# A change to a kernel

A Trainium2 kernel in raw Bass. Each change is traced through the code before it is run; then its result is given, and at the end why.

## The inputs

From the reference program:

~~~python
kernel_name = 'mk_sandwich_d1_jaxref_r4_2e5e98'
~~~

The reference program's inputs, by name, type and shape:

~~~text
L0_attn_hidden: float32 [8, 512, 256]
L0_attn_norm1_w: float32 [256]
L0_attn_norm2_w: float32 [256]
L0_attn_g_wq: float32 [256, 256]
L0_attn_g_kv_down: float32 [256, 64]
L0_attn_g_k_up: float32 [64, 64]
L0_attn_g_v_up: float32 [64, 64]
L0_attn_g_wo: float32 [256, 256]
L0_attn_l_wq: float32 [256, 256]
L0_attn_l_wk: float32 [256, 64]
L0_attn_l_wv: float32 [256, 64]
L0_attn_l_wo: float32 [256, 256]
L0_ffn_gate_w: float32 [256, 8]
L0_ffn_w1: float32 [8, 256, 1024]
L0_ffn_w2: float32 [8, 1024, 256]
L0_ffn_w3: float32 [8, 256, 1024]
~~~

## The kernel

This version passes the check below. Parts that the changes do not touch are left out, as marked.

~~~python
from contextlib import ExitStack
import concourse.bass as bass
from concourse import mybir
import numpy as np
F32 = mybir.dt.float32
F32R = mybir.dt.float32r
BF16 = mybir.dt.bfloat16
U32 = mybir.dt.uint32
I32 = mybir.dt.int32
ALU = mybir.AluOpType
ACT = mybir.ActivationFunctionType
AX = mybir.AxisListType
P = 128
B, S, D = 8, 512, 256
H, KVH, HD, LAT = 16, 4, 16, 64
WIN = 64
E, F = 8, 1024
TT = S // P
DH = D // P
# ... lines 20 to 22 left out
NTOK = B * S
MT = 256
REG = NTOK + MT
NTILES = 2 * NTOK // MT + E - 1
UNROLL = 3
SPARE = UNROLL + 1
ROWS = E * REG + SPARE * MT
# ... lines 30 to 34 left out
for _name, _n in (("ident", P), ("before", P), ("ones", P), ("mask0", P), ("mask1", P + WIN),
                  ("cos0", TT * HD), ("sin0", TT * HD), ("cos1", TT * HD), ("sin1", TT * HD),
                  ("expert", E), ("region", E), ("tile", NTILES + 2)):
# ... lines 38 to 51 left out
    return g * TT + CHUNKS[l][c][0]
def order(l, b):
    if l == 0:
        return 0 if isinstance(b, int) and b == 0 else 2 * b - 1
    return 2 * B - 1 if isinstance(b, int) and b == B - 1 else 2 * b + 2
def first_chunk(l, b):
    if l == 0:
        return 0 if isinstance(b, int) and b == 0 else (b - 1) * sum(NCH) + NCH[0]
# ... lines 60 to 65 stand in the diff
        self.base, self.n = b * per_batch, 0
    def did(self, ins):
        ins.then_inc(self.sem, 1)
        self.n += 1
        assert self.n <= self.per_batch
        return ins
    def settle(self):
        self.eng.wait_ge(self.sem, self.base + self.n)
    def end(self):
        assert self.n == self.per_batch, (self.n, self.per_batch)
def spread(ap, dims):
    return bass.AP(ap.tensor, ap.offset, [list(ap.ap[0])] + dims)
def attend(nc, A, dram):
    with ExitStack() as ctx:
        def sb(name, shape, dt=F32):
            return ctx.enter_context(nc.sbuf_tensor(name, shape, dt))
        def pb(name, shape, dt=F32):
            return ctx.enter_context(nc.psum_tensor(name, shape, dt))
        def sem(name):
            return ctx.enter_context(nc.semaphore(name))
        const, eps_ln, eps_rms = A["const"], A["eps_ln"], A["eps_rms"]
        counts, slot_f, top2 = A["counts"], A["slot_f"], A["top2"]
        def K(name, rows=P):
            at, n = CONST[name]
            return const[0:rows, at:at + n]
        ident = K("ident")
# ... lines 92 to 96 left out
        W = [sb(f"W{l}", [P, DH, NPROJ]) for l in range(2)]
        WO = [sb(f"WO{l}", [P, KVH // 2, D]) for l in range(2)]
        gate = sb("gate", [P, DH, E])
        normw = sb("normw", [P, 2, DH])
        down = sb("down", [P, DH, LAT])
        up = sb("up", [LAT, 2 * KVH * HD])
        downT = sb("downT", [LAT, DH, P])
        Xin = sb("Xin", [P, TT, D])
        Hs = sb("Hs", [P, 4 * TT * D])
        xn = sb("xn", [P, TT, D])
        xT = sb("xT", [P, DH, S])
# ... lines 108 to 132 left out
        Ff = sb("Ff", [P, TT, D])
        FT = sb("FT", [P, DH, S])
# ... lines 135 to 184 left out
        scored, exped = sem("scored"), sem("exped")
        pv_done = sem("pv_done")
        op_read, sums_inv, scaled, ot_done = sem("op_read"), sem("sums_inv"), sem("scaled"), sem("ot_done")
        wo_done = [sem(f"wo_done{l}") for l in two]
        resid = [sem(f"resid{l}") for l in two]
        xres_in = sem("xres_in")
        tail_v = sem("tail_v")
        var2_ready, ln2_done, rstd2_ready = sem("var2_ready"), sem("ln2_done"), sem("rstd2_ready")
# ... lines 193 to 199 stand in the diff
        def alone(eng, passed):
            eng.sem_inc(passed, 1)
        def program(eng, half, finish_only_wo):
            half(att=None, prep=(0, 0), wo=None, tail=None, prev=None)
            half(att=(0, 0), prep=(0, 1), wo=None, tail=None, prev=None)
            finish_only_wo(0, 0)
            half(att=(0, 1), prep=(1, 0), wo=None, tail=None, prev=0)
            half(att=(1, 0), prep=(0, 2), wo=(0, 1), tail=None, prev=0)
            with eng.Fori(2, B - 1) as i:
                half(att=(0, i), prep=(1, i - 1), wo=(1, i - 2), tail=None, prev=1)
                half(att=(1, i - 1), prep=(0, i + 1), wo=(0, i), tail=i - 2, prev=0)
            half(att=(0, B - 1), prep=(1, B - 2), wo=(1, B - 3), tail=None, prev=1)
            finish_only_wo(0, B - 1)
            half(att=(1, B - 2), prep=(1, B - 1), wo=None, tail=B - 3, prev=0)
            finish_only_wo(1, B - 2)
            half(att=(1, B - 1), prep=None, wo=None, tail=B - 2, prev=1)
            finish_only_wo(1, B - 1)
            half(att=None, prep=None, wo=None, tail=B - 1, prev=None)
        def va(l, b):
            own = isinstance(b, int) and b == (B - 1 if l else 0)
            return VA_own[l] if own else VA[l]
        def hs(b, t0=0, n=TT):
            return Hs[:, bass.ds((b % 4) * (TT * D) + t0 * D, n * D)]
# ... lines 223 to 228 left out
        def _(sp):
            sp.dma_start(const[:, :], dram["const"]).then_inc(A["const_in"], 16)
            for l, w in enumerate(("norm1_w", "norm2_w")):
                sp.dma_start(normw[:, l, :], dram[w].rearrange("(a p) -> p a", p=P),
                             allow_slow_non_contiguous=True).then_inc(nw_in, 16)
            sp.dma_start(down[:, :, :], dram["g_kv_down"].rearrange("(a p) n -> p a n", p=P)).then_inc(ups_in, 16)
            sp.dma_start(up[:, 0:KVH * HD], dram["g_k_up"]).then_inc(ups_in, 16)
            sp.dma_start(up[:, KVH * HD:], dram["g_v_up"]).then_inc(ups_in, 16)
            sp.dma_start(W[0][:, :, 0:D], dram["g_wq"].rearrange("(a p) n -> p a n", p=P)).then_inc(wts_in, 16)
            for w, at in (("l_wq", 0), ("l_wk", D), ("l_wv", NQK)):
                v = dram[w].rearrange("(a p) n -> p a n", p=P)
                sp.dma_start(W[1][:, :, at:at + v.shape[2]], v).then_inc(wts_in, 16)
            sp.dma_start(gate[:, :, :], dram["gate_w"].rearrange("(a p) n -> p a n", p=P)).then_inc(wts_in, 16)
            for l, w in enumerate(("g_wo", "l_wo")):
                v = dram[w].rearrange("(m two h d) n -> h two d m n", two=2, h=HPG, d=HD)
# ... lines 244 to 247 left out
            def load_x(b):
                sp.dma_start(Xin[:, :, :], dram["x"][bass.ds(b * S, S), :].rearrange("(t p) n -> p t n", p=P)
                             ).then_inc(x_in, 16)
            def half(att, prep, wo, tail, prev):
                if prep is not None:
                    l, b = prep
                    if l == 1 and not (isinstance(b, int) and b + 2 >= B):
                        sp.wait_ge(x_used, b + 2)
                        load_x(b + 2)
                    elif l == 0 and isinstance(b, int) and b < 2:
# ... lines 258 to 260 left out
                if tail is not None:
                    sp.wait_ge(x1_out, tail * 16 + 1)
                    sp.wait_ge(f_ready, tail + 1)
                    sp.dma_start(Xres[:, :, :], dram["x"][bass.ds(tail * S, S), :].rearrange("(t p) n -> p t n", p=P)
                                 ).then_inc(xres_in, 16)
                    sp.wait_ge(x1_ready, tail + 1)
                    sp.dma_start(dram["x1"][bass.ds(tail * S, S), :].rearrange("(t p) n -> p t n", p=P),
                                 Xres[:, :, :]).then_inc(x1_out, 16)
                if prep is not None:
                    l, b = prep
                    if not (isinstance(b, int) and b == 0):
# ... lines 272 to 283 left out
                    if not (isinstance(b, int) and b == 0):
                        sp.wait_ge(exped, first_chunk(l, b - 1) + NCH[l])
                    for g in range(KVH):
                        row = 64 * (g % 2)
                        q = q_stack[l][g]
                        sp.dma_start(QS[l][row:row + 64, g // 2, :].bitcast(F32),
                                     bass.AP(q.tensor, q.offset, [[0, 2], [HPG * S, 2 * HD], [1, HPG * S]])
                                     ).then_inc(stacked[l][g], 16)
                        for part in range(2):
                            k = k_stack[l][part, HD * g:HD * (g + 1)]
                            sp.dma_start(KS[l][row + 32 * part:row + 32 * part + 32, g, :].bitcast(F32),
                                         bass.AP(k.tensor, k.offset, [[0, 2], [S, HD], [1, S]])
# ... lines 296 to 301 stand in the diff
            for l in two:
                nc.gpsimd.memset(VA_own[l][:, :, :, :], 1.0).then_inc(setup_g, 1)
                nc.gpsimd.memset(VA[l][:, :, :, :], 1.0).then_inc(setup_g, 1)
                nc.gpsimd.memset(KS[l][:, :, :].bitcast(F32), 0.0).then_inc(setup_g, 1)
            def half(att, prep, wo, tail, prev):
                if prep is not None:
                    l, b = prep
                    for t in range(TT):
                        pool.wait_ge(roped[l], 4 * b + t + 1)
                        nc.gpsimd.tensor_tensor(R[:, t, :], R[:, t, :], T2[:, t % 2, :], ALU.add
                                                ).then_inc(rot_ready[l], 1)
                if tail is not None:
                    pool.wait_ge(slots_ready, tail + 1)
                    alone(pool, passed_g)
                    for t in range(TT):
                        for k in range(2):
                            c = 2 * t + k
# ... lines 319 to 326 stand in the diff
        def _(pe):
            mm, tr = nc.tensor.matmul, nc.tensor.transpose
            pe.wait_ge(A["const_in"], 16)
            pe.wait_ge(ups_in, 48)
            for a in range(DH):
                tr(PR[a][0:LAT, 0:P], down[:, a, :], ident).then_inc(setup_pe, 1)
            pe.wait_ge(setup_v, 1)
            for a in range(DH):
                mm(PR[2][:, P * a:P * (a + 1)], downT[:, a, :], up[:, :], start=True, stop=True
                   ).then_inc(setup_pe, 1)
            def score_unit(l, b, u, chunk0):
# ... lines 338 to 343 left out
                for n, (_, h0, nh, per) in chunks_of(l, u):
                    if not (isinstance(chunk0, int) and chunk0 + n < 2):
                        pe.wait_ge(exped, chunk0 + n - 1)
                    sc = SC[n % 2]
                    for j in range(0, nh, per):
                        out = spread(sc[:, 512 * (j // per):512 * (j // per) + 1], [[w, per], [1, w]])
                        q = QS[l][:, g // 2, (h0 + j) * S + kt * P:(h0 + j) * S + kt * P + 1]
                        mm(out, KS[l][:, g, kt * P:(kt + 1) * P], spread(q, [[S, per], [1, w]]),
                           start=True, stop=False)
                        out = spread(sc[:, 512 * (j // per):512 * (j // per) + 1], [[w, per], [1, mw]])
                        last = mm(out, ident_b[:, :], spread(mask_b[l][:, 0:1], [[0, per], [1, mw]]),
                                  start=False, stop=True)
                    last.then_inc(scored, 1)
            def pv_unit(l, b, a, u, chunk0):
# ... lines 358 to 361 left out
                if kt == 0 and not (isinstance(a, int) and a == 0 and g == 0):
                    pe.wait_ge(op_read, 4 * a + g)
                if kt == 0 and l == 1:
                    mm(OP[:, :], zeros_b[:, :], spread(ones_b[:, 0:1], [[0, S]]), start=True, stop=False)
# ... lines 366 to 373 left out
            def project_out(l, b, u):
                pe.wait_ge(ot_done, 2 * (order(l, b) + 1))
                if l == 0 and not (isinstance(b, int) and b < 2):
                    pe.wait_ge(resid[1], 2 * (b - 1))
                if l == 1:
                    pe.wait_ge(resid[0], 2 * min(b + 2, B) if isinstance(b, int) else 2 * (b + 2))
                for j in range(2):
                    for m in range(KVH // 2):
                        last = mm(PR[u][:, D * j:D * (j + 1)], OT[l][:, m, (2 * u + j) * P:(2 * u + j + 1) * P],
                                  WO[l][:, m, :], start=(m == 0), stop=(m == KVH // 2 - 1))
                last.then_inc(wo_done[l], 1)
            def half(att, prep, wo, tail, prev):
# ... lines 386 to 458 left out
            def finish(l, b):
                if b == 0:
                    pe.wait_ge(lo_done[0], 3 * 2)
                else:
                    pe.wait_ge(lo_done[1], 3 * (B - 1 if l == 0 else B))
# ... lines 464 to 467 left out
        def _(act):
            act.wait_ge(A["eps_set"], 2)
# ... lines 470 to 487 left out
            def half(att, prep, wo, tail, prev):
                at = places(att)
                for u in range(UNITS):
# ... lines 491 to 493 left out
                    if prep is not None:
# ... lines 495 to 519 left out
                        if u == at["parts"]:
                            if l == 1 and isinstance(b, int) and b == B - 1:
                                act.wait_ge(unstacked[1], UNSTACK * b)
                            elif l == 1:
                                act.wait_ge(unstacked[0], UNSTACK * min(b + 2, B) if isinstance(b, int) else UNSTACK * (b + 2))
# ... lines 525 to 534 left out
                    if tail is not None:
# ... lines 536 to 539 left out
                        if u == at["f_turn"][0]:
                            act.wait_ge(ft_psum, 2 * tail + 1)
# ... lines 542 to 544 left out
        def _(dve):
            v = nc.vector
            v.memset(eps_ln[:, :], EPS_LN).then_inc(A["eps_set"], 1)
            v.memset(eps_rms[:, :], EPS_RMS).then_inc(A["eps_set"], 1)
            dve.wait_ge(A["const_in"], 16)
# ... lines 550 to 553 left out
            dve.wait_ge(setup_pe, DH)
# ... lines 555 to 558 left out
            dve.wait_ge(setup_pe, 2 * DH)
# ... lines 560 to 566 left out
            def norm_stats(l, b, s):
# ... lines 568 to 585 left out
                else:
                    s.did(v.tensor_tensor(vv[:, :], mv[:, :, 0], mv[:, :, 0], ALU.mult))
                    s.settle()
                    v.tensor_tensor(vv[:, :], vv[:, :], mv[:, :, 1], ALU.add).then_inc(var_ready[1], 1)
            def layer_norm_h(b, s):
# ... lines 591 to 599 left out
                dve.sem_inc(x_used, 1)
                dve.sem_inc(var_ready[0], 1)
            def rms_x(l, b, s):
# ... lines 603 to 607 left out
                dve.sem_inc(xn_ready[l], 1)
# ... lines 609 to 631 left out
            def low_parts(l, b):
                if l == 1 and isinstance(b, int) and b == B - 1:
                    dve.wait_ge(unstacked[1], UNSTACK * b)
                elif l == 1:
                    dve.wait_ge(unstacked[0], UNSTACK * min(b + 2, B) if isinstance(b, int) else UNSTACK * (b + 2))
# ... lines 637 to 641 left out
                for n in range(3):
# ... lines 643 to 645 left out
                    v.tensor_tensor(o, i, h.bitcast(F32), ALU.subtract).then_inc(lo_done[l], 1)
            def normalise(l, a, g):
# ... lines 648 to 659 left out
                v.tensor_tensor(filled, blocks[:, :, 0:HD], spread(inv[:, 0:1], [[1, S // 32], [0, HD]]),
                                ALU.mult).then_inc(scaled, 1)
# ... lines 662 to 664 left out
            def residual(l, b, u):
                dve.wait_ge(wo_done[l], 2 * b + u + 1)
                h = hs(b, 2 * u, 2)
                v.tensor_tensor(h, h, PR[u][:, :], ALU.add).then_inc(resid[l], 1)
# ... lines 669 to 682 left out
            def tail_2(b, s):
                dve.wait_ge(rstd2_ready, 2 * b + 1)
                dve.wait_ge(xres_in, 16 * (b + 1))
                dve.wait_ge(f_free, b + 1)
# ... lines 687 to 693 left out
                dve.sem_inc(x1_ready, 1)
# ... lines 695 to 704 left out
            def tail_5(b, s):
# ... lines 706 to 723 left out
                    last = v.tensor_tensor(oh[:, k, :, :], spread(K("expert"), [[0, TT], [1, E]]),
                                           spread(ixf[:, 0, k:k + 1], [[2, TT], [0, E]]), ALU.is_equal)
                s.did(last)
                s.settle()
                v.tensor_tensor(ohb[:, :, :], oh[:, 0, :, :], oh[:, 1, :, :], ALU.add).then_inc(picks_ready, 1)
            def tail_6(b, s):
# ... lines 730 to 734 left out
                for k in range(2):
                    last = v.tensor_tensor(oh[:, k, :, :], oh[:, k, :, :], pos[:, :, :], ALU.mult)
                s.did(last)
                s.settle()
                rows = slot_f[:, bass.ds(b * (2 * TT), 2 * TT)].rearrange("p (t k) -> p t k", k=2)
                for k in range(2):
                    last = v.tensor_reduce(rows[:, :, k], oh[:, k, :, :], AX.X, ALU.add)
# ... lines 742 to 744 left out
                v.tensor_copy(slot_u[:, :], slot_f[:, bass.ds(b * (2 * TT), 2 * TT)]).then_inc(slots_ready, 1)
            def half(att, prep, wo, tail, prev):
# ... lines 747 to 753 left out
                if tail is not None:
                    ts = Steps(dve, tail_v, TAIL, tail)
                for u in range(UNITS):
# ... lines 757 to 773 left out
                    if tail is not None:
                        if u == at["stats"][0]:
                            tail_1(tail, ts)
                        if u == at["stats"][2]:
                            tail_2(tail, ts)
                        if u == at["stats"][4]:
                            tail_3(tail, ts)
                        if u == at["f_turn"][1]:
                            tail_4(tail, ts)
                        if u == at["logits"]:
                            tail_5(tail, ts)
                    if wo is not None and u in at["out"]:
                        residual(*wo, at["out"].index(u))
                    if tail is not None and u == at["ranks"]:
                        tail_6(tail, ts)
                        ts.end()
                if att is not None:
                    normalise(la, a, KVH - 1)
            def finish(l, b):
                for u in range(2):
                    residual(l, b, u)
# ... lines 795 to 803 stand in the diff
            return ctx.enter_context(nc.sbuf_tensor(name, shape, dt))
        def pb(name, shape, dt=F32):
            return ctx.enter_context(nc.psum_tensor(name, shape, dt))
        def sem(name):
            return ctx.enter_context(nc.semaphore(name))
        const, counts, slot_f = A["const"], A["counts"], A["slot_f"]
        def K(name):
            at, n = CONST[name]
            return const[:, at:at + n]
        ident = K("ident")
        NT1 = NTILES + 2
        cnt_i = sb("cnt_i", [P, E], I32)
# ... lines 816 to 821 stand in the diff
        first_f = sb("first_f", [P, NT1])
        row_f = sb("row_f", [P, NT1])
        row_i = sb("row_i", [P, NT1], I32)
        expert_i = sb("expert_i", [P, NT1], I32)
        fresh_f = sb("fresh_f", [P, NT1])
        fresh_i = sb("fresh_i", [P, NT1], I32)
        live_f = sb("live_f", [P, NT1])
        live_i = sb("live_i", [P, NT1], I32)
        round_f = sb("round_f", [P, 1])
        round_i = sb("round_i", [P, 1], I32)
        pad_f = sb("pad_f", [P, E])
        pad_i = sb("pad_i", [P, E], I32)
        NSLOT = 2 * TT * B
# ... lines 835 to 842 stand in the diff
        xg = sb("xg", [P, UNROLL, MT // P, D])
        hx, lx = sb("hx", [P, UNROLL, DH, MT], F32R), sb("lx", [P, UNROLL, DH, MT], F32R)
        gate_s = sb("gate_s", [P, RING, MT])
        prod = sb("prod", [P, RING, MT])
        hh, lh = sb("hh", [P, RING, MT], F32R), sb("lh", [P, RING, MT], F32R)
        ys = sb("ysb", [P, UNROLL, MT // P, D])
        HB = [pb(f"HB{n}", [P, 2 * MT]) for n in range(RING)]
        XB = pb("XB", [P, DH * MT])
        YB = [pb(f"YB{n}", [P, MT // P, D]) for n in range(UNROLL)]
        table_v, table_ready = sem("table_v"), sem("table_ready")
# ... lines 853 to 859 stand in the diff
        l2_done, y_read = sem("l2_done"), sem("y_read")
        passed = sem("epassed")
        block = ctx.enter_context(nc.Block())
        def tiles(eng, tile):
            for s in range(UNROLL):
                tile(s, 0, s)
            with eng.Fori(1, SURE) as r:
                for s in range(UNROLL):
                    tile(r * UNROLL + s, r, s)
            with eng.Fori(SURE, NTILES // UNROLL) as r:
                live = eng.value_load(live_i[0:1, bass.ds(r * UNROLL, 1)], min_val=0, max_val=1)
                with eng.If(live):
                    for s in range(UNROLL):
                        tile(r * UNROLL + s, r, s)
# ... lines 874 to 882 stand in the diff
            with eng.Else():
                otherwise()
        def quarter(q):
            c, n = slice(HP * q, HP * (q + 1)), slice(HP // P * q, HP // P * (q + 1))
            return ((raw1[:, :, c], hi1[:, :, c], lo1[:, :, c]), (raw3[:, :, c], hi3[:, :, c], lo3[:, :, c]),
# ... lines 888 to 919 stand in the diff
                sp.sem_inc(passed, 1)
                at = sp.value_load(row_i[0:1, bass.ds(j, 1)], min_val=0, max_val=ROWS - MT)
                sp.dma_start(xg[:, s, :, :], dram["xs"][bass.ds(at, MT), :].rearrange("(m p) n -> p m n", p=P)
                             ).then_inc(x_in[s], 16)
            def store_y(j, r, s):
# ... lines 925 to 932 stand in the diff
                ahead = (s + 2) % UNROLL
                load_x(j + 2, r if s == 0 else r + 1, ahead)
                load_weights(j + 1)
                if not (isinstance(j, int) and j == 0):
                    store_y(j - 1, r if s else r - 1, (s - 1) % UNROLL)
            j, r = tiles(sp, tile)
            store_y(j, r, UNROLL - 1)
            for s in range(UNROLL):
                sp.wait_ge(y_out[s], 16 * (r + 1))
# ... lines 942 to 948 stand in the diff
            nc.gpsimd.memset(zeros[:, :, :], 0.0).then_inc(table_v, 1)
        @block.tensor
        def _(pe):
            mm = nc.tensor.matmul
            def turn_x(j, r, s):
                pe.wait_ge(x_in[s], 16 * (r + 1))
                if not (isinstance(j, int) and j == 0):
                    pe.wait_ge(x_lo, j)
                for m in range(MT // P):
                    for a in range(DH):
                        last = nc.tensor.transpose(XB[:, a * MT + m * P:a * MT + (m + 1) * P],
                                                   xg[:, s, m, a * P:(a + 1) * P], ident)
                last.then_inc(x_psum, 1)
            def first(j, s, f):
                n, k, c = FC * j + f, f % RING, slice(f * P, (f + 1) * P)
                if f % 2 == 0:
                    pe.wait_ge(w_lo, NQ * j + f // 2 + 1)
                if f == 0:
                    pe.wait_ge(x_lo, j + 1)
                if not (isinstance(n, int) and n < RING):
                    pe.wait_ge(gated, n - RING + 1)
                for i, (hi, lo) in enumerate(((hi1, lo1), (hi3, lo3))):
                    out = HB[k][:, i * MT:(i + 1) * MT]
                    for a in range(DH):
                        for p, (w, x) in enumerate(((hi, hx), (hi, lx), (lo, hx))):
                            last = mm(out, w[:, a, c], x[:, s, a, :], start=(a == 0 and p == 0),
                                      stop=(a == DH - 1 and p == 2))
                last.then_inc(h_psum, 1)
            def second(j, s, f):
                n, k = FC * j + f, f % RING
                pe.wait_ge(h_lo, n + 1)
                for m in range(MT // P):
                    for p, (h, w) in enumerate(((hh, hi2), (hh, lo2), (lh, hi2))):
                        last = mm(YB[s][:, m, :], h[:, k, m * P:(m + 1) * P], w[:, f, :],
                                  start=(f == 0 and m == 0 and p == 0),
                                  stop=(f == FC - 1 and m == MT // P - 1 and p == 2))
                last.then_inc(l2_done, 1)
            turn_x(0, 0, 0)
            def tile(j, r, s):
                for f in range(FC):
                    first(j, s, f)
                    if f >= LP:
                        if f == LP and not (isinstance(r, int) and r == 0):
                            pe.wait_ge(y_read, j - UNROLL + 1)
                        second(j, s, f - LP)
                    elif not (isinstance(j, int) and j == 0):
                        second(j - 1, (s - 1) % UNROLL, FC - LP + f)
                    if f == 4:
                        nxt = (s + 1) % UNROLL
                        turn_x(j + 1, r if nxt else r + 1, nxt)
            j, _ = tiles(pe, tile)
            for f in range(FC - LP, FC):
                second(j, UNROLL - 1, f)
        SPLIT = {4: (0, 1), 6: (1, 1), 0: (2, 0), 2: (3, 0)}
# ... lines 1003 to 1011 stand in the diff
                        last = nc.scalar.activation(hi, raw, ACT.Copy)
                    last.then_inc(w_hi, 1)
# ... lines 1014 to 1020 stand in the diff
                                     ).then_inc(x_hi, 1)
            def evacuate(j, r, s):
                act.wait_ge(l2_done, FC * (j + 1))
# ... lines 1024 to 1032 stand in the diff
                    if f in SPLIT:
                        q, ahead = SPLIT[f]
                        split(j + ahead, q)
                    act.wait_ge(h_psum, n + 1)
                    if not (isinstance(n, int) and n < RING):
                        act.wait_ge(gated, n - RING + 1)
                    nc.scalar.activation(gate_s[:, k, :], HB[k][:, 0:MT], ACT.Silu).then_inc(silu_done, 1)
                    if f == LP and not (isinstance(j, int) and j == 0):
                        evacuate(j - 1, r if s else r - 1, (s - 1) % UNROLL)
                    if f == 4:
                        x_high(j + 1, (s + 1) % UNROLL)
            j, r = tiles(act, tile)
            evacuate(j, r, UNROLL - 1)
        @block.vector
        def _(dve):
            v = nc.vector
            steps = Steps(dve, table_v, 0, 0)
            steps.n, steps.per_batch = 1, 99
            def did(ins):
                steps.did(ins)
                steps.settle()
# ... lines 1054 to 1062 stand in the diff
            did(v.tensor_tensor(of_past[:, :, :], past[:, :, :], spread(nt[:, 0:1], [[0, NT1], [1, E]]), ALU.mult))
            did(v.tensor_reduce(expert_f[:, :], past[:, :, :], AX.X, ALU.add))
            did(v.tensor_reduce(first_f[:, :], of_past[:, :, :], AX.X, ALU.add))
            did(v.tensor_tensor(row_f[:, :], tile_no[:, 0:NT1], first_f[:, :], ALU.subtract))
            did(v.tensor_scalar(row_f[:, :], row_f[:, :], float(MT), None, ALU.mult))
            did(v.scalar_tensor_tensor(row_f[:, :], expert_f[:, :], float(REG), row_f[:, :], ALU.mult, ALU.add))
            did(v.tensor_copy(row_i[:, :], row_f[:, :]))
            did(v.tensor_scalar(live_f[:, :], expert_f[:, :], float(E), None, ALU.is_lt))
            did(v.tensor_copy(live_i[:, :], live_f[:, :]))
            at = SURE * UNROLL
            did(v.tensor_reduce(round_f[:, :], live_f[:, at:NTILES:UNROLL], AX.X, ALU.add))
            did(v.tensor_scalar(round_f[:, :], round_f[:, :], float(SURE - 1), None, ALU.add))
            did(v.tensor_copy(round_i[:, :], round_f[:, :]))
# ... lines 1076 to 1085 stand in the diff
            did(v.tensor_tensor(step[:, :], move[:, 1:E], move[:, 0:E - 1], ALU.subtract))
            did(v.tensor_tensor(beyond[:, :, :], spread(slot_f[:, 0:1], [[1, NSLOT], [0, E - 1]]),
                                spread(K("region")[:, 1:2], [[0, NSLOT], [1, E - 1]]), ALU.is_ge))
# ... lines 1089 to 1111 stand in the diff
                    if f in SPLIT:
                        q, ahead = SPLIT[f]
                        split(j + ahead, q)
                    dve.wait_ge(silu_done, n + 1)
                    if not (isinstance(n, int) and n < RING):
                        dve.wait_ge(l2_done, n - RING + 1)
                    v.tensor_tensor(prod[:, k, :], gate_s[:, k, :], HB[k][:, MT:2 * MT], ALU.mult).then_inc(gated, 1)
                    dve.wait_ge(gated, n + 1)
                    v.tensor_copy(hh[:, k, :], prod[:, k, :]).then_inc(h_hi, 1)
                    dve.wait_ge(h_hi, n + 1)
                    v.tensor_tensor(lh[:, k, :], prod[:, k, :], hh[:, k, :].bitcast(F32), ALU.subtract
                                    ).then_inc(h_lo, 1)
                    if f == 4:
                        x_low(j + 1, (s + 1) % UNROLL)
            tiles(dve, tile)
def combine(nc, A, dram):
    with ExitStack() as ctx:
        def sb(name, shape, dt=F32):
            return ctx.enter_context(nc.sbuf_tensor(name, shape, dt))
        def sem(name):
            return ctx.enter_context(nc.semaphore(name))
        slot_f, top2, eps_ln = A["slot_f"], A["top2"], A["eps_ln"]
        RB = 2
        NG = 2 * TT
        slots = sb("slots", [P, B * NG], U32)
        stage = sb("stage", [P, RB, NG], U32)
        diff = sb("diff", [P, B * TT])
        expd = sb("expd", [P, B * TT])
        den = sb("den", [P, B * TT])
        wt = sb("wt", [P, B * TT, 2])
        got = sb("got", [P, RB, NG, D])
        x1 = sb("x1s", [P, RB, TT, D])
        z = sb("z", [P, RB, TT, D])
        res = sb("res", [P, RB, TT, D])
# ... lines 1146 to 1157 left out
        chain, passed = sem("cchain"), sem("cpassed")
        block = ctx.enter_context(nc.Block())
        def batches(eng, batch):
            for n in range(RB):
                batch(n, 0, n)
            with eng.Fori(1, B // RB) as r:
                for n in range(RB):
                    batch(r * RB + n, r, n)
        def rows(name, b):
            return dram[name][bass.ds(b * S, S), :].rearrange("(t p) n -> p t n", p=P)
        @block.sync
        def _(sp):
            def batch(b, r, n):
                if not (isinstance(r, int) and r == 0):
# ... lines 1172 to 1175 left out
        def _(pool):
            def batch(b, r, n):
# ... lines 1178 to 1180 left out
                pool.sem_inc(passed, 1)
                nc.gpsimd.tensor_copy(stage[:, n, :], slots[:, bass.ds(b * NG, NG)]).then_inc(staged, 1)
                pool.wait_ge(staged, b + 1)
                pool.sem_inc(passed, 1)
# ... lines 1185 to 1191 left out
        def _(act):
# ... lines 1193 to 1203 left out
            for n in range(RB):
                act.wait_ge(out_done[n], 16 * (B // RB))
        @block.vector
        def _(dve):
            v = nc.vector
            steps = Steps(dve, setup_v, 0, 0)
            steps.per_batch = 99
            def did(ins):
                steps.did(ins)
                steps.settle()
            did(v.tensor_copy(slots[:, :], slot_f[:, :]))
            t2 = top2[:, :].rearrange("p (t k) -> p t k", k=2)
            did(v.tensor_tensor(diff[:, :], t2[:, :, 1], t2[:, :, 0], ALU.subtract))
            dve.wait_ge(exp_done, 1)
            did(v.tensor_scalar(den[:, :], expd[:, :], 1.0, None, ALU.add))
            did(v.reciprocal(wt[:, :, 0], den[:, :]))
            did(v.tensor_tensor(wt[:, :, 1], expd[:, :], wt[:, :, 0], ALU.mult))
            wflat = wt[:, :, :].rearrange("p t k -> p (t k)")
            def batch(b, r, n):
                s = Steps(dve, chain, 4, b)
                s.did(v.tensor_copy(wts[:, n, :], wflat[:, bass.ds(b * NG, NG)]))
                s.settle()
                dve.wait_ge(gathered[n], 16 * NG * (r + 1))
                for t in range(TT):
                    last = v.tensor_scalar(z[:, n, t, :], got[:, n, 2 * t, :], wts[:, n, 2 * t:2 * t + 1], None, ALU.mult)
                s.did(last)
                s.settle()
                for t in range(TT):
                    last = v.scalar_tensor_tensor(z[:, n, t, :], got[:, n, 2 * t + 1, :], wts[:, n, 2 * t + 1:2 * t + 2],
                                                  z[:, n, t, :], ALU.mult, ALU.add)
                last.then_inc(summed, 1)
                dve.wait_ge(summed, b + 1)
                dve.sem_inc(passed, 1)
# ... lines 1237 to 1240 left out
                dve.sem_inc(passed, 1)
# ... lines 1242 to 1245 left out
                if not (isinstance(r, int) and r == 0):
                    dve.wait_ge(out_done[n], 16 * r)
                for t in range(TT):
                    last = v.tensor_scalar(res[:, n, t, :], z[:, n, t, :], mv[:, n, t, 0:1], rr[:, n, t:t + 1],
                                           ALU.subtract, ALU.mult)
# ... lines 1251 to 1253 left out
                v.tensor_tensor(res[:, n, :, :], res[:, n, :, :], x1[:, n, :, :], ALU.add).then_inc(res_ready, 1)
            batches(dve, batch)
def sandwich(nc, dram, out):
    for name, rows in (("x1", NTOK), ("xs", ROWS), ("ys", NTILES * MT)):
        dram[name] = nc.dram_tensor(name, [rows, D], F32, kind="Internal").ap()
    dram["out"] = out
    with ExitStack() as ctx:
        def sb(name, shape):
# ... lines 1262 to 1267 stand in the diff
        experts(nc, A, dram)
        combine(nc, A, dram)
def constants():
    c = np.zeros((P, NCONST), np.float32)
    def put(name, x):
        at, n = CONST[name]
        c[:, at:at + n] = x
    r = np.arange(P)
# ... lines 1276 to 1288 left out
    put("expert", np.arange(E)[None, :])
    put("region", np.arange(E)[None, :] * REG)
    put("tile", np.arange(NTILES + 2)[None, :])
    return c
_ATTN = ["norm1_w", "norm2_w", "g_wq", "g_kv_down", "g_k_up", "g_v_up", "g_wo", "l_wq", "l_wk", "l_wv", "l_wo"]
def kernel(**inputs):
# ... lines 1295 to 1297 left out
    arrays = {"x": _np.asarray(inputs["L0_attn_hidden"]).reshape(NTOK, D), "const": constants()}
# ... lines 1299 to 1301 left out
    for n in ("w1", "w3"):
        arrays[n] = _np.asarray(inputs["L0_ffn_" + n]).reshape(E * D, F)
    arrays["w2"] = _np.asarray(inputs["L0_ffn_w2"]).reshape(E * F, D)
    arrays = {n: _np.ascontiguousarray(a) for n, a in arrays.items()}
    nc = _bacc.Bacc("TRN2", target_bir_lowering=False, num_devices=1)
    dram = {n: nc.dram_tensor(f"in_{n}", a.shape, F32, kind="ExternalInput").ap() for n, a in arrays.items()}
    out = nc.dram_tensor("out_0", (NTOK, D), F32, kind="ExternalOutput").ap()
    sandwich(nc, dram, out)
    r = _run(nc, [{f"in_{n}": a for n, a in arrays.items()}], core_ids=[0])
    return r.results[0]["out_0"].reshape(B, S, D)
~~~

## The check

Each version is built for the chip and then run in the instruction-level simulator with its race detector on. The run must end, and the outputs must be finite and agree with the reference within bounds. A version can fail by a data race, a semaphore race, a deadlock, NaN or inf, wrong values, a read of memory that it has not written, or a refusal by the build. The simulator fills memory that was never written with NaN and refuses most reads of bytes that still belong to an earlier tile.

## Change 1, to the kernel above

~~~diff
--- before.py
+++ after.py
@@ -60,6 +60,15 @@
     if isinstance(b, int) and b == B - 1:
         return NCH[0] + (B - 1) * sum(NCH)
     return b * sum(NCH) + 2 * NCH[0]
+NQ, FC = 4, F // P
+HP = F // NQ
+def load_quarter(eng, A, dram, e, q):
+    c, n = slice(HP * q, HP * (q + 1)), slice(HP // P * q, HP // P * (q + 1))
+    for w in ("w1", "w3"):
+        eng.dma_start(A["raw_" + w][:, :, c], dram[w][bass.ds(e * D, D), c].rearrange("(a p) n -> p a n", p=P)
+                      ).then_inc(A["raw_in"][q], 16)
+    eng.dma_start(A["raw_w2"][:, n, :], dram["w2"][bass.ds(e * F + HP * q, HP), :].rearrange("(a p) n -> p a n", p=P)
+                  ).then_inc(A["raw_in"][q], 16)
 class Steps:
     def __init__(self, eng, sem, per_batch, b):
         self.eng, self.sem, self.per_batch = eng, sem, per_batch
@@ -193,7 +202,7 @@
         x1_ready, x1_out = sem("x1_ready"), sem("x1_out")
         f_ready, ft_psum, ft_act, ft_dve = sem("f_ready"), sem("ft_psum"), sem("ft_act"), sem("ft_dve")
         logits_done, picks_ready, pos_done = sem("logits_done"), sem("picks_ready"), sem("pos_done")
-        slots_ready, scattered = sem("slots_ready"), sem("scattered")
+        slots_ready, scattered = sem("slots_ready"), A["scattered"]
         f_free = sem("f_free")
         passed_v, passed_g = sem("passed_v"), sem("passed_g")
         block = ctx.enter_context(nc.Block())
@@ -296,6 +305,8 @@
                                          ).then_inc(stacked[l][g], 16)
             sp.sem_inc(x1_out, 1)
             program(sp, half, lambda l, b: None)
+            for q in range(NQ):
+                load_quarter(sp, A, dram, 0, q)
             sp.wait_ge(x1_out, 16 * B + 1)
         @block.gpsimd
         def _(pool):
@@ -319,8 +330,9 @@
                             nc.gpsimd.indirect_dma_start(
                                 dram["xs"], bass.IndirectOffsetOnAxis(ap=slot_u[:, c:c + 1], axis=0),
                                 Ff[:, t, :], None).then_inc(scattered, 16)
-                    pool.wait_ge(scattered, 16 * 2 * TT * (tail + 1))
-                    pool.sem_inc(f_free, 1)
+                    if not (isinstance(tail, int) and tail == B - 1):
+                        pool.wait_ge(scattered, 16 * 2 * TT * (tail + 1))
+                        pool.sem_inc(f_free, 1)
             pool.sem_inc(f_free, 1)
             program(pool, half, lambda l, b: None)
         @block.tensor
@@ -795,9 +807,8 @@
             dve.sem_inc(f_ready, 1)
             program(dve, half, finish)
             v.tensor_tensor(counts[:, :], base[:, :], K("region"), ALU.subtract)
-NQ, FC = 4, F // P
 SURE = -(-2 * NTOK // MT // UNROLL)
-HP, LP, RING = 256, 3, 4
+LP, RING = 3, 4
 def experts(nc, A, dram):
     with ExitStack() as ctx:
         def sb(name, shape, dt=F32):
@@ -816,6 +827,7 @@
         nt_i = sb("nt_i", [P, E], I32)
         nt = sb("nt", [P, E])
         ends = sb("ends", [P, E])
+        upto = sb("upto", [P, E, E])
         past = sb("past", [P, NT1, E])
         of_past = sb("of_past", [P, NT1, E])
         expert_f = sb("expert_f", [P, NT1])
@@ -835,8 +847,7 @@
         move, step = sb("move", [P, E]), sb("step", [P, E - 1])
         beyond, moved = sb("beyond", [P, NSLOT, E - 1]), sb("moved", [P, NSLOT])
         zeros = sb("zeros", [P, MT // P, D])
-        raw1, raw3 = sb("raw1", [P, DH, F]), sb("raw3", [P, DH, F])
-        raw2 = sb("raw2", [P, FC, D])
+        raw1, raw2, raw3 = A["raw_w1"], A["raw_w2"], A["raw_w3"]
         hi1, lo1 = sb("hi1", [P, DH, F], F32R), sb("lo1", [P, DH, F], F32R)
         hi3, lo3 = sb("hi3", [P, DH, F], F32R), sb("lo3", [P, DH, F], F32R)
         hi2, lo2 = sb("hi2", [P, FC, D], F32R), sb("lo2", [P, FC, D], F32R)
@@ -853,7 +864,7 @@
         zeroed = sem("zeroed")
         x_in = [sem(f"xg_in{n}") for n in range(UNROLL)]
         y_out = [sem(f"y_out{n}") for n in range(UNROLL)]
-        raw_in = [sem(f"raw_in{q}") for q in range(NQ)]
+        raw_in = A["raw_in"]
         x_psum, x_hi, x_lo = sem("x_psum"), sem("x_hi"), sem("x_lo")
         w_hi, w_lo = sem("w_hi"), sem("w_lo")
         h_psum, silu_done, gated, h_hi, h_lo = (sem("h_psum"), sem("silu_done"), sem("gated"), sem("h_hi"), sem("h_lo"))
@@ -874,9 +885,6 @@
             r = eng.value_load(round_i[0:1, 0:1], min_val=SURE - 1, max_val=NTILES // UNROLL - 1)
             return r * UNROLL + UNROLL - 1, r
         def where_fresh(eng, j, work, otherwise):
-            if isinstance(j, int) and j == 0:
-                work()
-                return
             fresh = eng.value_load(fresh_i[0:1, bass.ds(j, 1)], min_val=0, max_val=1)
             with eng.If(fresh):
                 work()
@@ -888,32 +896,23 @@
                     (raw2[:, n, :], hi2[:, n, :], lo2[:, n, :]))
         @block.sync
         def _(sp):
+            def load_weights(j):
+                for q in range(NQ):
+                    if isinstance(j, int) and j == 0:
+                        sp.wait_ge(raw_in[q], 48)
+                    else:
+                        sp.wait_ge(w_lo, NQ * (j - 1) + q + 1)
+                        sp.sem_inc(passed, 1)
+                    def load():
+                        e = sp.value_load(expert_i[0:1, bass.ds(j, 1)], min_val=0, max_val=E - 1)
+                        load_quarter(sp, A, dram, e, q)
+                    where_fresh(sp, j, load, lambda: sp.sem_inc(raw_in[q], 48))
             sp.wait_ge(table_ready, 1)
+            load_weights(0)
             for e in range(E):
                 at = sp.value_load(pad_i[0:1, e:e + 1], min_val=0, max_val=ROWS - MT)
                 sp.dma_start(dram["xs"][bass.ds(at, MT), :].rearrange("(m p) n -> p m n", p=P), zeros[:, :, :]
                              ).then_inc(zeroed, 16)
-            for m in range(SPARE):
-                r0 = E * REG + m * MT
-                sp.dma_start(dram["xs"][r0:r0 + MT, :].rearrange("(m p) n -> p m n", p=P), zeros[:, :, :]
-                             ).then_inc(zeroed, 16)
-            for j in range(SURE * UNROLL, NTILES):
-                sp.dma_start(dram["ys"][j * MT:(j + 1) * MT, :].rearrange("(m p) n -> p m n", p=P), zeros[:, :, :]
-                             ).then_inc(zeroed, 16)
-            def load_weights(j):
-                for q in range(NQ):
-                    c, n = slice(HP * q, HP * (q + 1)), slice(HP // P * q, HP // P * (q + 1))
-                    if not (isinstance(j, int) and j == 0):
-                        sp.wait_ge(w_lo, NQ * (j - 1) + q + 1)
-                    sp.sem_inc(passed, 1)
-                    def load():
-                        e = sp.value_load(expert_i[0:1, bass.ds(j, 1)], min_val=0, max_val=E - 1)
-                        for w, raw in (("w1", raw1), ("w3", raw3)):
-                            sp.dma_start(raw[:, :, c], dram[w][bass.ds(e * D, D), c].rearrange("(a p) n -> p a n", p=P)
-                                         ).then_inc(raw_in[q], 16)
-                        sp.dma_start(raw2[:, n, :], dram["w2"][bass.ds(e * F + HP * q, HP), :]
-                                     .rearrange("(a p) n -> p a n", p=P)).then_inc(raw_in[q], 16)
-                    where_fresh(sp, j, load, lambda: sp.sem_inc(raw_in[q], 48))
             def load_x(j, r, s):
                 if not (isinstance(r, int) and r == 0):
                     sp.wait_ge(x_psum, j - UNROLL + 1)
@@ -925,8 +924,8 @@
                 sp.wait_ge(y_read, j + 1)
                 sp.dma_start(dram["ys"][bass.ds(j * MT, MT), :].rearrange("(m p) n -> p m n", p=P), ys[:, s, :, :]
                              ).then_inc(y_out[s], 16)
-            load_weights(0)
             sp.wait_ge(zeroed, 16 * (E + SPARE + NTILES - SURE * UNROLL))
+            sp.wait_ge(A["scattered"], 16 * 2 * TT * B)
             load_x(0, 0, 0)
             load_x(1, 0, 1)
             def tile(j, r, s):
@@ -942,7 +941,7 @@
             for s in range(2):
                 sp.wait_ge(x_in[s], 16 * (r + 2))
             for q in range(NQ):
-                sp.wait_ge(raw_in[q], 48 * (j + 2))
+                sp.wait_ge(raw_in[q], 48 * (j + 3))
             sp.sem_inc(passed, 1)
         @block.gpsimd
         def _(pool):
@@ -1003,9 +1002,17 @@
         @block.scalar
         def _(act):
             nc.scalar.preload_act_table(ACT.Silu)
+            act.wait_ge(table_v, 1)
+            for m in range(SPARE):
+                r0 = E * REG + m * MT
+                act.dma_start(dram["xs"][r0:r0 + MT, :].rearrange("(m p) n -> p m n", p=P), zeros[:, :, :]
+                              ).then_inc(zeroed, 16)
+            for j in range(SURE * UNROLL, NTILES):
+                act.dma_start(dram["ys"][j * MT:(j + 1) * MT, :].rearrange("(m p) n -> p m n", p=P), zeros[:, :, :]
+                              ).then_inc(zeroed, 16)
             def split(j, q):
                 def high():
-                    act.wait_ge(raw_in[q], 48 * (j + 1))
+                    act.wait_ge(raw_in[q], 48 * (j + 2))
                     if not (isinstance(j, int) and j == 0):
                         act.wait_ge(l2_done, FC * (j - 1) + 2 * q + 2)
                     for raw, hi, _ in quarter(q):
@@ -1014,7 +1021,10 @@
                 def otherwise():
                     act.wait_ge(w_hi, NQ * j + q)
                     act.sem_inc(w_hi, 1)
-                where_fresh(act, j, high, otherwise)
+                if isinstance(j, int) and j == 0:
+                    high()
+                else:
+                    where_fresh(act, j, high, otherwise)
             def x_high(j, s):
                 act.wait_ge(x_psum, j + 1)
                 nc.scalar.activation(hx[:, s, :, :], XB[:, :].rearrange("p (a n) -> p a n", a=DH), ACT.Copy
@@ -1024,9 +1034,9 @@
                 if not (isinstance(r, int) and r == 0):
                     act.wait_ge(y_out[s], 16 * r)
                 nc.scalar.activation(ys[:, s, :, :], YB[s][:, :, :], ACT.Copy).then_inc(y_read, 1)
-            x_high(0, 0)
             split(0, 0)
             split(0, 1)
+            x_high(0, 0)
             def tile(j, r, s):
                 for f in range(FC):
                     n, k = FC * j + f, f % RING
@@ -1054,9 +1064,11 @@
             did(v.tensor_scalar(cnt_i[:, :], counts[:, :], float(MT - 1), None, ALU.add))
             did(v.tensor_scalar(nt_i[:, :], cnt_i[:, :], MT.bit_length() - 1, None, ALU.arith_shift_right))
             did(v.tensor_copy(nt[:, :], nt_i[:, :]))
-            did(v.tensor_copy(ends[:, 0:1], nt[:, 0:1]))
-            for e in range(1, E):
-                did(v.tensor_tensor(ends[:, e:e + 1], ends[:, e - 1:e], nt[:, e:e + 1], ALU.add))
+            no = K("expert")
+            did(v.tensor_tensor(upto[:, :, :], spread(no[:, 0:1], [[1, E], [0, E]]), spread(no[:, 0:1], [[0, E], [1, E]]),
+                                ALU.is_ge))
+            did(v.tensor_tensor(upto[:, :, :], upto[:, :, :], spread(nt[:, 0:1], [[0, E], [1, E]]), ALU.mult))
+            did(v.tensor_reduce(ends[:, :], upto[:, :, :], AX.X, ALU.add))
             tile_no = K("tile")
             did(v.tensor_tensor(past[:, :, :], spread(tile_no[:, 0:1], [[1, NT1], [0, E]]),
                                 spread(ends[:, 0:1], [[0, NT1], [1, E]]), ALU.is_ge))
@@ -1076,10 +1088,31 @@
             did(v.tensor_scalar(expert_f[:, :], expert_f[:, :], float(E - 1), None, ALU.min))
             did(v.tensor_copy(expert_i[:, :], expert_f[:, :]))
             did(v.tensor_tensor(fresh_f[:, 1:NT1], expert_f[:, 1:NT1], expert_f[:, 0:NT1 - 1], ALU.not_equal))
-            did(v.tensor_copy(fresh_i[:, 1:NT1], fresh_f[:, 1:NT1]))
+            did(v.tensor_scalar(fresh_f[:, 0:1], expert_f[:, 0:1], 1.0, None, ALU.min))
+            did(v.tensor_copy(fresh_i[:, :], fresh_f[:, :]))
             did(v.tensor_tensor(pad_f[:, :], counts[:, :], K("region"), ALU.add))
             did(v.tensor_copy(pad_i[:, :], pad_f[:, :]))
             dve.sem_inc(table_ready, 1)
+            def split(j, q):
+                def low():
+                    dve.wait_ge(w_hi, NQ * j + q + 1)
+                    for raw, hi, lo in quarter(q):
+                        last = v.tensor_tensor(lo, raw, hi.bitcast(F32), ALU.subtract)
+                    last.then_inc(w_lo, 1)
+                def otherwise():
+                    dve.wait_ge(w_lo, NQ * j + q)
+                    dve.sem_inc(w_lo, 1)
+                if isinstance(j, int) and j == 0:
+                    low()
+                else:
+                    where_fresh(dve, j, low, otherwise)
+            def x_low(j, s):
+                dve.wait_ge(x_hi, j + 1)
+                v.tensor_tensor(lx[:, s, :, :], XB[:, :].rearrange("p (a n) -> p a n", a=DH),
+                                hx[:, s, :, :].bitcast(F32), ALU.subtract).then_inc(x_lo, 1)
+            split(0, 0)
+            split(0, 1)
+            x_low(0, 0)
             did(v.tensor_tensor(move[:, :], ends[:, :], nt[:, :], ALU.subtract))
             did(v.tensor_scalar(move[:, :], move[:, :], float(MT), None, ALU.mult))
             did(v.tensor_tensor(move[:, :], move[:, :], K("region"), ALU.subtract))
@@ -1089,23 +1122,6 @@
             did(v.tensor_tensor(beyond[:, :, :], beyond[:, :, :], spread(step[:, 0:1], [[0, NSLOT], [1, E - 1]]), ALU.mult))
             did(v.tensor_reduce(moved[:, :], beyond[:, :, :], AX.X, ALU.add))
             did(v.tensor_tensor(slot_f[:, :], slot_f[:, :], moved[:, :], ALU.add))
-            def split(j, q):
-                def low():
-                    dve.wait_ge(w_hi, NQ * j + q + 1)
-                    for raw, hi, lo in quarter(q):
-                        last = v.tensor_tensor(lo, raw, hi.bitcast(F32), ALU.subtract)
-                    last.then_inc(w_lo, 1)
-                def otherwise():
-                    dve.wait_ge(w_lo, NQ * j + q)
-                    dve.sem_inc(w_lo, 1)
-                where_fresh(dve, j, low, otherwise)
-            def x_low(j, s):
-                dve.wait_ge(x_hi, j + 1)
-                v.tensor_tensor(lx[:, s, :, :], XB[:, :].rearrange("p (a n) -> p a n", a=DH),
-                                hx[:, s, :, :].bitcast(F32), ALU.subtract).then_inc(x_lo, 1)
-            x_low(0, 0)
-            split(0, 0)
-            split(0, 1)
             def tile(j, r, s):
                 for f in range(FC):
                     n, k = FC * j + f, f % RING
@@ -1262,6 +1278,9 @@
             return ctx.enter_context(nc.sbuf_tensor(name, shape, F32))
         A = {"const": sb("const", [P, NCONST]), "eps_ln": sb("eps_ln", [P, 1]), "eps_rms": sb("eps_rms", [P, 1]),
              "counts": sb("counts", [P, E]), "slot_f": sb("slot_f", [P, 2 * TT * B]), "top2": sb("top2", [P, 2 * TT * B]),
+             "raw_w1": sb("raw_w1", [P, DH, F]), "raw_w3": sb("raw_w3", [P, DH, F]), "raw_w2": sb("raw_w2", [P, FC, D]),
+             "raw_in": [ctx.enter_context(nc.semaphore(f"raw_in{q}")) for q in range(NQ)],
+             "scattered": ctx.enter_context(nc.semaphore("scattered")),
              "const_in": ctx.enter_context(nc.semaphore("const_in")),
              "eps_set": ctx.enter_context(nc.semaphore("eps_set"))}
         attend(nc, A, dram)
~~~

### Trace

1. Hunks in order.
 - `load_quarter` is new at module level, and `NQ`, `FC`, `HP` move up to it; buffers `raw_w1/w3/w2`, semaphores `raw_in[q]`.
 - `scattered` comes from `A`.
 - SP in `attend` loads expert 0's four quarters after `program`.
 - Pool skips the last batch's `scattered` wait and `f_free` increment.
 - `upto` [P,8,8] is new; `raw1..3` and `raw_in` come from `A`.
 - `where_fresh` loses its j == 0 case.
 - SP in `experts`: new `load_weights`, fewer zero DMAs, a wait on `A["scattered"]`, final wait `48 * (j + 3)`.
 - ACT: waits `table_v`, issues the SPARE and tail `ys` zero DMAs; raw wait becomes `48 * (j + 2)`; `x_high(0, 0)` follows the splits.
 - DVE: `ends` by mask and reduce; `fresh_i` column 0; splits and `x_low` ahead of the `move` chain.
 - `sandwich` allocates the shared buffers and semaphores.

2. Does `raw_in[q]` count correctly? `attend` issues three DMAs per quarter at 16 each: 48. In `load_weights(0)` SP runs `sp.wait_ge(raw_in[q], 48)`, then either reloads (+48) or runs `sp.sem_inc(raw_in[q], 48)`: 96. ACT at j = 0 waits 48*2 = 96. At j = 1 SP adds 48, giving 144 = 48*3. After the last tile j, weights have been requested through j + 1, giving 48*(j + 3), the new final wait. The first 48 is complete before any second contribution starts, so a partial DMA count cannot stand in for it. Closed.

3. Can a j = 0 reload overwrite raw data in use? It is issued after the 48 wait, and ACT reads only at 96. With the tile's expert 0, `fresh_f[:, 0:1]` = min(0,1) = 0 and no reload follows; with expert 3 it is 1 and all quarters reload. `fresh_i[:, :]` is fully written, since columns 1 onward come from `not_equal` and column 0 from the new line. `table_ready` follows those settled ops. Closed.

4. `ends`: `upto[e, e']` = (e >= e'), times `nt[e']`, reduced over e'. For nt = 2,1,3 the first results are 2,3,6, as the removed serial sum gave. Each step is settled before the next. The spreads are broadcast inputs with dim 0 unchanged. Closed.

5. Does moving `x_high` and `x_low` cause a cycle? ACT: split q0, split q1, `x_high`. DVE: low q0, low q1, `x_low`. Low q0 needs `w_hi` 1, from ACT's first split. SP waits for the table, loads weights, then waits `zeroed`: E + SPARE + (39 - 33) = 8 + 4 + 6 = 18 DMAs, 288. SP issues 8 and ACT issues 10 before its splits. PE's `turn_x` needs `x_in`, which follows `zeroed` and `scattered`. No cycle.

6. Does the dropped last wait on Pool hurt? The last scatters read `Ff`, and Pool's explicit wait for them is gone. SP waits `16 * 2 * TT * B` = 16*64 = 1024 before reading `xs`, so DRAM reads are covered. Pads start at `counts + region` and the SPARE rows at `E * REG`, outside the scattered rows. Whether the bytes of `Ff` are reused by an early `experts` tensor depends on allocations in lines left out, so the reuse itself cannot be read off the print. No later `f_free` wait needs the skipped increment: the last one, at b = 7, wants 8, and the initial one plus seven gives 8.

7. Who writes `zeros` before ACT's DMAs read it? Pool runs `nc.gpsimd.memset(zeros[:, :, :], 0.0).then_inc(table_v, 1)`. ACT runs `act.wait_ge(table_v, 1)` and then `act.dma_start(..., zeros[:, :, :])`. The question is whether `table_v` >= 1 means the memset.

8. Other increments of `table_v`: DVE has `steps = Steps(dve, table_v, 0, 0)` and `steps.n, steps.per_batch = 1, 99`. `did` calls `ins.then_inc(self.sem, 1)`, so every table op increments `table_v` too. The first DVE op in the hunk is `did(v.tensor_scalar(cnt_i[:, :], counts[:, :], ...))`, standing straight after the definition of `did`; no wait on the memset comes before it.

9. Values by hand. Start 0. DVE issues `cnt_i` on 8 elements per partition; Pool issues a memset of 2*256 = 512 elements per partition. If DVE completes first, `table_v` = 1 from DVE alone. DVE then settles at `base + n` = 0 + 2 and holds until the memset adds the second. ACT's threshold is 1, so it passes with the memset unfinished. If Pool completes first, the same value 1 means the memset. Two different increments can meet ACT's wait.

10. Does something else order ACT after Pool? ACT's only earlier instruction is `preload_act_table(ACT.Silu)`, which has no tie to Pool. The Trainium skill's overview says each engine has its own instruction stream and they synchronise only through semaphores. The zero DMAs formerly stood on SP behind `sp.wait_ge(table_ready, 1)`, and that follows DVE settles that need the memset's increment. SP's remaining pad DMAs still have that protection; ACT's ten do not.

11. Consequence: the semaphore wait is ambiguous on the printed code, whatever the timing. If DVE's short op wins, the DMA also reads `zeros` during or before the memset, an unordered SBUF read and write, with stale or unwritten bytes going to the spare rows.

12. Space: the 24 KiB of raw buffers now live through `attend`, whose total cannot be formed from the printed lines; `experts` gains 256 bytes.

13. Weighing: steps 2 to 5 close. The `Ff` reuse in step 6 is possible and rests on unseen lines. Steps 7 to 10 give a fault independent of data: ACT's `table_v` >= 1 can be met by DVE's increment instead of Pool's. A semaphore race is expected first, with the data race on `zeros` as its alternate report.

Verdict before the run: it fails with a semaphore race (chance of passing: 7 in 100).

### Result

The version failed with a semaphore race.

~~~text
SemaphoreRace: Activation (I-9396) waits for semaphore $192 table_v >= 1, which can be met by Pool (I-7545) (incremented it to 1) and also by DVE (I-10771) (incremented it to 2): on hardware the wait may pass after either.
~~~

## Trying a fix

Steps 8 to 10 found it: Activation I-9396 is ACT's `table_v >= 1`, Pool I-7545 the memset of `zeros`, DVE I-10771 the first `did`. Kept on `table_v`, the repair can require both first increments; threshold 2 does, with no new semaphore.

~~~diff
--- before.py
+++ after.py
@@ -1003,5 +1003,5 @@
         def _(act):
             nc.scalar.preload_act_table(ACT.Silu)
-            act.wait_ge(table_v, 1)
+            act.wait_ge(table_v, 2)
             for m in range(SPARE):
                 r0 = E * REG + m * MT
~~~

DVE settles at 2 after its first increment, so its later increments follow the two that ACT now counts, and the memset is necessarily one of these. No cycle arises: neither increment depends on ACT in this block. No space is added. The remaining risk is a hidden fault. Chance of passing: 66 in 100.

The patched version passed the check.

The run confirms that counting both first increments closes the reported fault; the patched version was not run on a chip. The patch cures: `table_v` reaches 2 only with the memset done, and all ten zero DMAs stay on ACT. It gives up a little independence, since ACT now also waits for DVE's `cnt_i` op, and the threshold is tied to `steps.n` starting at 1. The printed code shows no other place to mend.

## Why change 1 failed

The deciding rule comes from the message: a wait must not be open to different increments when only one of them is meant. An increment left uncounted is safe when it is ordered after the wait or after the counted ones; at a threshold of 1 the memset's was neither. Before the change the zero DMAs stood on SP behind `table_ready`, which follows DVE's settles, and the first of those wants the sum of both increments. By the Trainium skill's overview, engines synchronise only through semaphores, so a chip could copy unset `zeros` to DRAM. Whether an output would change is not run.

The trace in hindsight. Steps 8 to 10 decided it, and they hold: two incrementers of `table_v`, a threshold of 1, and no order between Pool's memset and DVE's first op or between Pool and ACT. Recounted: 8 + 4 + 6 = 18 zero DMAs, 288; 16*64 = 1024; 48*(j + 3); ten DMAs on ACT.

The `Ff` doubt of step 6 rested on left-out allocations. The patched version keeps that skipped wait and passed, which settles it for the simulator only. Step 12 could not form the space total; the patched version keeps the same buffers, so the build accepts them. The data race on `zeros` in steps 11 and 13 was not reported; the wait for 2 orders ACT's DMAs after the memset and so closes it too.

To carry over. When a change makes a new engine wait on an existing semaphore, list every engine that increments it and check that the threshold can be met only by the increments meant. A counter shared by Pool and DVE served a wait for the sum of both, not a wait for 1.
